# A change to a kernel

A Trainium2 kernel in raw Bass. Each change is traced through the code before it is run; then its result is given, and at the end why.

## The inputs

From the reference program:

~~~python
kernel_name = 'mk_seq_postln_d1_jaxref_r4_1a4246'
~~~

The reference program's inputs, by name, type and shape:

~~~text
L0_attn_hidden_states: float32 [16, 512, 256]
L0_attn_Wq: float32 [256, 256]
L0_attn_Wk: float32 [256, 256]
L0_attn_Wv: float32 [256, 256]
L0_attn_Wb: float32 [4, 256]
L0_attn_qconv_w: float32 [256, 4]
L0_attn_kconv_w: float32 [256, 4]
L0_attn_vconv_w: float32 [256, 4]
L0_attn_fir_short_w: float32 [4, 64, 3]
L0_attn_fir_long_w: float32 [4, 64, 63]
L0_attn_gate_w1: float32 [512, 288]
L0_attn_gate_b1: float32 [512]
L0_attn_gate_w2: float32 [16, 512]
L0_attn_log_temp: float32 [4]
L0_attn_base_bias: float32 [4, 4]
L0_attn_floor_raw: float32 [4, 4]
L0_attn_onorm_w: float32 [64]
L0_attn_Wo: float32 [256, 256]
L0_ffn_router_w: float32 [256, 8]
L0_ffn_router_b: float32 [8]
L0_ffn_we_gate: float32 [8, 256, 256]
L0_ffn_we_up: float32 [8, 256, 256]
L0_ffn_we_down: float32 [8, 256, 256]
~~~

## The kernel

This version passes the check below. Parts that the changes do not touch are left out, as marked.

~~~python
from contextlib import ExitStack
import concourse.bass as bass
from concourse import mybir
F32 = mybir.dt.float32
F32R = mybir.dt.float32r
BF16 = mybir.dt.bfloat16
U32 = mybir.dt.uint32
I32 = mybir.dt.int32
ALU = mybir.AluOpType
ACT = mybir.ActivationFunctionType
AX = mybir.AxisListType
P = 128
BATCH, SEQ, D = 16, 512, 256
HEADS, DH = 4, 64
TOKENS = BATCH * SEQ
TILES = TOKENS // P
TPB = SEQ // P
CH = D // P
PAIRS = BATCH // 2
PT = 2 * TPB
# ... lines 21 to 26 left out
def need(eng, sem, value):
    if isinstance(value, int) and value <= 0:
        return
    eng.wait_ge(sem, value)
def hold(eng, sem, value):
    need(eng, sem, value)
    if not isinstance(value, int):
        eng.nop(nofuse=True)
# ... lines 35 to 41 left out
def conv_and_fir(nc, t):
    G = BATCH * CH
    HALF = P // 2
    TB, RV, NF, XB, LAG = 8, 4, 3, 4, 4
    QUAD = OCT // 2
    OCTETS = D // OCT
    with ExitStack() as ctx:
        def sb(name, shape, dt=F32):
            return ctx.enter_context(nc.sbuf_tensor("A_" + name, shape, dt))
# ... lines 51 to 53 left out
        def sem(name):
            sems.append(nc.alloc_semaphore(name="A_" + name))
            return sems[-1]
# ... lines 57 to 107 left out
        with nc.Block() as block:
# ... lines 109 to 273 left out
            def _(dve):
                dve.wait_ge(weights_in, 48)
                def rest_taps(n):
                    dve.wait_ge(tap3, n + 1)
                    for k in range(1, TAPS):
                        need(dve, taps, 3 * n + k - 1)
                        nc.vector.scalar_tensor_tensor(
                            conv[:, n % 2, k:], ps_x[n % 2][:, :SEQ - k], cw[:, n % CH, 3 - k:4 - k],
                            conv[:, n % 2, k:], ALU.mult, ALU.add).then_inc(taps, 1)
                def short_middle(n):
                    u = n % 3
                    dve.wait_ge(sh_start, n + 1)
                    nc.vector.scalar_tensor_tensor(
                        sh_t[:, u, 1:], v_t[:, u, HALF:HALF + SEQ - 1], fw[:, n % CH, 1:2], sh_t[:, u, 1:],
                        ALU.mult, ALU.add).then_inc(sh_own, 1)
                def short_last(n):
# ... lines 290 to 295 left out
                    nc.vector.scalar_tensor_tensor(
                        sh_t[:, u, 2:], v_t[:, u, HALF:HALF + SEQ - 2], fw[:, n % CH, 0:1], sh_t[:, u, 2:],
                        ALU.mult, ALU.add).then_inc(sh_ready, 1)
# ... lines 299 to 320 left out
NEXP, TOPK = 8, 2
# ... lines 322 to 326 left out
HID_CH = GATE_HID // P
BLK = 32
# ... lines 329 to 335 stand in the diff
            for k in range(TOPK):
                c = (b * TPB + j) * TOPK + k
                pool.indirect_dma_start(t["xs_d"][:, :], bass.IndirectOffsetOnAxis(ap=slot_u[:, c:c + 1], axis=0),
                                        x1[:, b, j, :], None).then_inc(done, 16)
def delta_and_gate(nc, t, keep):
    with ExitStack() as ctx:
        def sb(name, shape, dt=F32):
            return ctx.enter_context(nc.sbuf_tensor("B_" + name, shape, dt))
        def ps(name, shape=(P, 512)):
            return ctx.enter_context(nc.psum_tensor("B_ps_" + name, list(shape), F32))
        def sem(name):
            return ctx.enter_context(nc.semaphore("B_" + name))
# ... lines 348 to 355 left out
        before = sb("before", [P, P], BF16); ones = sb("ones", [P, P], BF16)
# ... lines 357 to 373 left out
        sh = sb("sh", [P, 2, TPB, D]); lo = sb("lo", [P, 2, TPB, D]); x1, slot_u = keep["x1"], keep["slot_u"]
        hid = sb("hid", [P, HID_CH, SEQ])
        bnst = sb("bn", [P, PT, PATHS, HEADS, 6]); dm = sb("dm", [P, PT, STATS // 2]); gst = sb("gst", [P, PT, 3, STATS])
        st_t = sb("st_t", [3 * STATS, SEQ], F32R)
        lg = sb("lg", [P, UNITS, PATHS]); s32 = sb("s32", [P, UNITS]); r32 = sb("r32", [P, UNITS])
# ... lines 379 to 385 stand in the diff
        z1 = z
        xg = (xg_own[:], ru[:].rearrange("p k b h d -> p k (b h d)"))
# ... lines 388 to 391 left out
        X = [ps("x0"), ps("x1")]
# ... lines 393 to 414 left out
        weighed, mixd, mix = sem("values_weighed"), sem("mix_rest"), [sem(f"mix_dve{i}") for i in range(2)]
        sq_ok, rms_rt = sem("rms_squared"), sem("rms_rooted")
# ... lines 417 to 423 stand in the diff
        xd = t["xT"].rearrange("(c p) n -> p c n", p=P)
        tok = lambda n: t[n].rearrange("(t p) c -> p t c", p=P)
        POOL_C = 14 + 4 + 6
        SOLVE = 2 * (BLK - 2)
# ... lines 428 to 434 stand in the diff
            @block.sync
            def _(sp):
# ... lines 437 to 449 left out
                def load_xa(p):
                    hold(sp, beta_mm, p)
                    hold(sp, projected, 8 * p)
                    sp.dma_start(xa[:], xd[:, :, bass.ds(p * PTOK, PTOK)]).then_inc(xa_in, 16)
# ... lines 454 to 463 left out
                def load_x1(i):
                    hold(sp, scattered, 16 * PT * TOPK * i)
                    hold(sp, x1_out, 32 * i)
                    for b in range(2):
                        r = bass.ds(i * PT + b * TPB, TPB)
                        sp.dma_start(x1[:, b, :, 0:D], tok("x")[:, r, :]).then_inc(x_in[b], 16)
                def load_xg(i, b):
# ... lines 471 to 475 left out
                    sp.dma_start(xg[b], xd[:, :, bass.ds(i * PTOK + b * SEQ, SEQ)]).then_inc(xg_in[b], 16)
                def load_v(i):
                    hold(sp, mixd, 4 * i)
                    sp.dma_start(v_tok[:], tok("v_d")[:, bass.ds(i * PT, PT), :]).then_inc(v_in, 16)
# ... lines 480 to 509 left out
                def step(i, has_prev, has_next, has_after):
                    load_xg(i, 0)
                    if has_prev:
                        store_x1(i - 1)
                    load_xg(i, 1)
                    if has_next:
                        solve_dmas(i + 1)
                    if has_after:
                        load_xa(i + 2)
                    if has_next:
                        solved_dmas(i + 1)
                    if has_next:
                        load_v(i + 1)
                    load_x1(i)
                    if has_next:
                        load_paths(i + 1)
# ... lines 526 to 530 left out
                sp.wait_ge(r_out, 4 * PAIRS)
                for dst, name in ((keep["wg"], "we_gate"), (keep["wu"], "we_up"), (keep["wd"], "we_down")):
                    for e in range(NEXP):
                        sp.dma_start(dst[:, e], t[name][e].rearrange("(c p) n -> p c n", p=P)).then_inc(keep["experts_in"], 16)
                store_x1(PAIRS - 1)
                sp.wait_ge(x1_out, 32 * PAIRS)
            @block.gpsimd
            def _(pool):
# ... lines 539 to 545 left out
                pool.memset(x1[:], 0.0).then_inc(pool_c, 1)
# ... lines 547 to 561 left out
                pool.memset(m_acc[:], 0.0).then_inc(pool_c, 1)
# ... lines 563 to 573 left out
                def mask_at(p):
# ... lines 575 to 577 left out
                    flat = at_t.rearrange("p t h s -> p (t h) s")
                    pool.affine_select(out=flat, in_=flat, compare_op=ALU.is_ge, fill=0.0, base=0,
# ... lines 580 to 585 stand in the diff
                pool.memset(xf[:], 0.0).then_inc(pool_c, 1)
                pool.memset(s_bd[:], 0.0).then_inc(pool_c, 1)
# ... lines 588 to 590 left out
                def step(i, has_prev, has_next):
                    if has_next:
                        fill_blocks(i + 1)
                    if has_prev:
                        scatter(i - 1)
                    if has_next:
                        mask_at(i + 1)
# ... lines 598 to 601 left out
                pool.wait_ge(scattered, 16 * PT * TOPK * (PAIRS - 1))
            @block.tensor
            def _(pe):
# ... lines 605 to 829 left out
                def gate(i, b, has_prev, has_next):
                    half = 2 * i + b
                    if has_prev and not b:
                        pe.wait_ge(rt, RT * (i - 1) + 1)
                    pe.wait_ge(st_dve, ST * (i + 1))
                    for j in range(TPB):
                        w = nc.tensor.transpose(TR[0:3 * STATS, j * P:(j + 1) * P],
                                                gst[:, b * TPB + j].rearrange("p k s -> p (k s)"), ident[:])
                    w.then_inc(st_turned, 1)
                    pe.wait_ge(xg_in[b], 16 * (i + 1))
                    for c in range(HID_CH):
                        if b == 0 and c == 0:
                            pe.wait_ge(taps, 24 * (i + 2) if has_next else 24 * (i + 1))
                        if not (b == 0 and c < 2):
                            pe.wait_ge(gelu_ok, 4 * half + c - 1)
                        for k in range(CH):
                            mm(X[c % 2][:], w1x[:, k, c * P:(c + 1) * P], xg[b][:, k, :], start=k == 0, stop=False)
                        if c == 0:
                            pe.wait_ge(st_kept, half + 1)
                        mm(X[c % 2][:], w1s[:, c * P:(c + 1) * P], st_t[:], start=False, stop=True).then_inc(gate_mm, 1)
                        if has_next and b == 0 and c == 0:
                            turn_norms(i + 1, 1)
                        if has_prev and has_next and b == 0 and c == 1:
                            rank(i - 1)
                    pe.wait_ge(gelu_ok, 4 * (half + 1))
                    if b:
                        pe.wait_ge(raw_kept, half)
                    elif has_next:
                        for k in a_kept:
                            pe.wait_ge(k, 4 * (i + 2))
                    else:
                        pe.wait_ge(r_ub, 4 * (i + 1))
                    for c in range(HID_CH):
                        w = mm(B2[c * LANE:(c + 1) * LANE, :], w2[:, c, :], hid[:, c, :], start=True, stop=True)
                    w.then_inc(raw_mm, 1)
# ... lines 865 to 916 left out
                def rank(i):
                    pe.wait_ge(rt, RT * i + 7)
                    pe.wait_ge(rn_ok, 2 * min(i + 3, PAIRS) if isinstance(i, int) else 2 * (i + 3))
                    at, end = 2 * P, 2 * P + PT * NEXP
# ... lines 921 to 941 left out
                def step(i, has_prev, has_next):
                    if has_next:
                        project(i + 1, 0)
                        betas(i + 1)
                    merges(i)
                    pe.wait_ge(m_dve, 9 * (i + 1))
                    solve_rows(i, 0)
                    pe.wait_ge(m_act, 9 * (i + 1))
                    if has_prev:
                        turn_mix(i - 1)
                    recur(i, has_prev, has_next)
                    if has_next:
                        stage1b(i + 1, i - 1 if has_prev else None)
                    else:
                        router(i - 1)
                        turn_routes(i - 1)
                        rank(i - 1)
                    for b in range(2):
                        gate(i, b, has_prev, has_next)
                    if has_next:
                        at_first(i + 1)
                    for b in range(2):
                        turn_logits(i, b, has_prev, has_next)
                    if has_next:
                        at_rest(i + 1)
# ... lines 967 to 980 left out
            def _(act):
# ... lines 982 to 1055 left out
                def keep_at(p):
                    for n_ in range(PT):
                        jj, par = (1, 0, 3, 2)[n_ // 2], n_ % 2
                        act.wait_ge(at_mm, 8 * p + n_ + 1)
                        A(at_t[:, 2 * jj:2 * jj + 2, par::2, :],
                          (B2, B3, B4, B5)[2 * (jj % 2) + par][:].rearrange("p (t m s) -> p t m s", t=2, m=2),
                          ACT.Copy).then_inc(at_kept, 1)
                def merge(i, k):
                    c = lambda x: x.rearrange("p (u k) -> p u k", k=BLK)
                    c2 = lambda x: x.rearrange("p (u k) -> p u k", k=2 * BLK)
                    cp = lambda out, in_: A(out, in_, ACT.Copy).then_inc(m_act, 1)
# ... lines 1067 to 1086 left out
                def keep_u(i, s):
                    act.wait_ge(r_u, 4 * i + s + 1)
                    A(u_sb.rearrange("p b h d -> p (b h d)"), B2[:], ACT.Copy).then_inc(r_ub, 1)
                def keep_o(i):
                    for k in range(4):
# ... lines 1092 to 1095 left out
                        A(o_t[:, b, m, :], tails[m][:], ACT.Copy).then_inc(o_kept, 1)
                def recur(i, has_prev, has_next):
# ... lines 1098 to 1105 left out
                    for s in range(1, TPB):
# ... lines 1107 to 1111 left out
                        if has_prev and s == 3:
                            keep_x1(i - 1, 0)
                        keep_u(i, s)
                        if has_prev and s == 2:
                            apply_norm(i - 1)
                        if has_next and s == 3:
# ... lines 1118 to 1124 stand in the diff
                    A(st_t[:], TR[0:3 * STATS, :], ACT.Copy).then_inc(st_kept, 1)
                    need(act, raw_mm, half)
# ... lines 1127 to 1132 stand in the diff
                    half = 2 * i + b
                    act.wait_ge(mix[b], 7 * i + 4)
# ... lines 1135 to 1138 left out
                    A(s32[:, 16 * b:16 * b + 16], s32[:, 16 * b:16 * b + 16], ACT.Sqrt, bias=eps5[:, 0:1],
                      scale=1.0 / DH).then_inc(rms_rt, 1)
# ... lines 1141 to 1153 left out
                def merge_and_mix(i, has_next, has_after):
                    act.wait_ge(sm_dve, 11 * i + 4)
                    A(lg[:], lg[:], ACT.Exp).then_inc(sm_exp, 1)
# ... lines 1157 to 1180 left out
                def keep_x1(i, b):
                    act.wait_ge(wo_mm, 4 * (i + 1))
                    for m in range(CH):
                        act.wait_ge(x1_turned, 4 * i + 2 * b + m + 1)
                        A(o_t[:, b, m, :], tails[m][:], ACT.Copy).then_inc(x1_kept, 1)
# ... lines 1186 to 1197 left out
                def step(i, has_prev, has_next, has_after):
                    recur(i, has_prev, has_next)
                    if has_next:
                        stage1b(i + 1, i - 1 if has_prev else None)
# ... lines 1202 to 1208 stand in the diff
                step(0, False, True, True)
                with act.Fori(1, PAIRS - 2) as i:
                    step(i, True, True, True)
                step(PAIRS - 2, True, True, False)
                step(PAIRS - 1, True, False, False)
                keep_o(PAIRS - 1)
                root_norm(PAIRS - 1)
                apply_norm(PAIRS - 1)
# ... lines 1217 to 1222 stand in the diff
                dve.wait_ge(w_in, 16 * 19)
                V.memset(eps6[:], 1e-6).then_inc(dve_c, 1)
                V.memset(eps5[:], 1e-5).then_inc(dve_c, 1)
                V.tensor_scalar(wo[:], wo[:], onw[:, 0:1], None, ALU.mult).then_inc(dve_c, 1)
# ... lines 1227 to 1230 left out
                V.tensor_scalar(base8[:], iota8[:], float(CAP), None, ALU.mult).then_inc(dve_c, 1)
                dve.wait_ge(act_c, 3)
                V.tensor_scalar(floor16[:], floor16[:], 0.05, None, ALU.mult).then_inc(dve_c, 1)
                V.tensor_scalar(itemp[:], itemp[:], 1e-4, None, ALU.add).then_inc(dve_c, 1)
                dve.wait_ge(dve_c, 7)
                V.reciprocal(itemp[:], itemp[:]).then_inc(dve_c, 1)
                dve.wait_ge(w1_high, 1)
                low = slice(2 * STATS, 3 * STATS)
                V.tensor_tensor(w1s[low, :], w1_in[low], w1s[low, :], ALU.subtract).then_inc(dve_c, 1)
                dve.wait_ge(pool_c, POOL_C + 3)
                V.tensor_reduce(sel[:], ident[:].rearrange("p (c k) -> p k c", k=LANE)[:, 0:16, :], AX.X,
                                ALU.add).then_inc(dve_c, 1)
                def taps_of(p, g):
                    gg = g % 4
                    dve.wait_ge(tap3, 8 * p + g + 1)
                    for k in range(1, TAPS):
                        need(dve, taps, 24 * p + 3 * g + k - 1)
                        V.scalar_tensor_tensor(conv[:, g % 2, k:], X[g % 2][:, :SEQ - k],
                                               cw[:, g // 4, gg % CH, 3 - k:4 - k], conv[:, g % 2, k:],
                                               ALU.mult, ALU.add).then_inc(taps, 1)
# ... lines 1251 to 1255 left out
                def keep_k(p, j):
# ... lines 1257 to 1259 left out
                    V.tensor_tensor(
                        k_tok[:, b * TPB:(b + 1) * TPB, m * P:(m + 1) * P].rearrange("p t (h d) -> p t h d", d=DH),
                        (TR, B2)[j % 2][:].rearrange("p (t h d) -> p t h d", h=2, d=DH),
                        rk_.unsqueeze(3).to_broadcast([P, TPB, 2, DH]), ALU.mult).then_inc(k_kept, 1)
                def stage1b(p, last=None, first=False):
# ... lines 1265 to 1270 left out
                    V.tensor_scalar(beta[:], tanh, 0.5, 0.5, ALU.mult, ALU.add).then_inc(beta_ok, 1)
                    V.tensor_scalar(nbeta[:], tanh, -0.5, -0.5, ALU.mult, ALU.add).then_inc(beta_ok, 1)
# ... lines 1273 to 1502 left out
                def scale_mix(i, b):
                    r = r32[:, 16 * b:16 * b + 16]
                    dve.wait_ge(rms_rt, 2 * i + b + 1)
                    V.reciprocal(r, s32[:, 16 * b:16 * b + 16]).then_inc(mix[b], 1)
                    dve.wait_ge(mix[b], 7 * i + 6)
                    V.tensor_tensor(v3(lo[:, b]), v3(lo[:, b]), r.unsqueeze(2).to_broadcast([P, 16, DH]),
                                    ALU.mult).then_inc(mix[b], 1)
                def first_rows(i):
# ... lines 1511 to 1513 left out
                    V.tensor_tensor(r_sb, vv[:, :, 0], bb[:, :, 0, :].unsqueeze(3).to_broadcast([P, 2, HEADS, DH]),
                                    ALU.mult).then_inc(r_r, 1)
# ... lines 1516 to 1540 left out
                def add_out(i, b):
                    dve.wait_ge(x_in[b], 16 * (i + 1))
                    for j in range(2):
                        dve.wait_ge(wo_mm, 4 * i + 2 * b + j + 1)
                        V.tensor_tensor(x1[:, b, 2 * j:2 * j + 2, 0:D], x1[:, b, 2 * j:2 * j + 2, 0:D],
                                        tails[j][:].rearrange("p (t c) -> p t c", c=D), ALU.add).then_inc(ln, 1)
# ... lines 1547 to 1556 left out
                def scale_norm(i):
                    dve.wait_ge(ln_rt, i + 1)
                    V.reciprocal(rstd[:], rstd[:]).then_inc(ln, 1)
                    dve.wait_ge(ln, LN * i + 7)
# ... lines 1561 to 1567 stand in the diff
                    hold(dve, rt, c + 1)
                    dve.nop(nofuse=True)
                    for j in range(PT):
                        w = V.max(mx8[:, j], rl[:, j])
                    w.then_inc(rt, 1)
                    hold(dve, rt, c + 2)
                    dve.nop(nofuse=True)
                    for j in range(PT):
                        w = V.max_index(mi8[:, j], mx8[:, j], rl[:, j])
                    w.then_inc(rt, 1)
# ... lines 1578 to 1584 stand in the diff
                    dve.wait_ge(rt, c + 6)
                    o4 = oh[:].rearrange("p (t k) e -> p t k e", k=TOPK)
                    V.tensor_tensor(m_bf[:], o4[:, :, 0, :], o4[:, :, 1, :], ALU.add).then_inc(rt, 1)
                    xr = x1[:].rearrange("p b t c -> p (b t) c")
                    V.tensor_copy(xr[:, :, TOK2], tok2[:])
                    V.tensor_copy(xr[:, :, SECOND], ef[:].rearrange("p (t k) -> p t k", k=TOPK)[:, :, 1]).then_inc(carried, 1)
                    dve.wait_ge(carried, 2 * i + 1)
                    V.tensor_scalar(tok2[:], tok2[:], float(2 * PTOK), None, ALU.add).then_inc(carried, 1)
                def place(i):
                    c = RT * i
                    o4 = oh[:].rearrange("p (t k) e -> p t k e", k=TOPK)
                    dve.wait_ge(ranked, i + 1)
                    V.tensor_tensor(rk[:], SM[:, 2 * P:2 * P + PT * NEXP].rearrange("p (t e) -> p t e", e=NEXP),
                                    base8[:].unsqueeze(1).to_broadcast([P, PT, NEXP]), ALU.add).then_inc(rt, 1)
                    dve.wait_ge(rt, c + 8)
                    V.tensor_tensor(o4, o4, rk[:].unsqueeze(2).to_broadcast([P, PT, TOPK, NEXP]), ALU.mult).then_inc(rt, 1)
                    dve.wait_ge(rt, c + 9)
                    V.tensor_reduce(slot_f[:], oh[:], AX.X, ALU.add).then_inc(rt, 1)
                    dve.wait_ge(rt, c + 10)
                    dve.nop(nofuse=True)
                    V.tensor_copy(slot_u[:], slot_f[:]).then_inc(rt, 1)
                    V.tensor_reduce(m_sum[:], m_bf[:].rearrange("p t e -> p e t"), AX.X, ALU.add).then_inc(rt, 1)
                    dve.wait_ge(rt, c + 12)
                    V.tensor_tensor(m_acc[:], m_acc[:], m_sum[:], ALU.add).then_inc(rt, 1)
# ... lines 1609 to 1616 left out
                def step(i, has_prev, has_next, has_after):
                    recur(i, has_prev, has_next)
                    if has_next:
                        stage1b(i + 1, i - 1 if has_prev else None)
                        solver(i + 1)
                    else:
                        choose(i - 1)
                        stats(i)
                        place(i - 1)
                    merge_and_mix(i, has_next, has_after)
# ... lines 1627 to 1638 left out
EXTRA = NEXP
NMOE = TOKENS * TOPK // P + EXTRA
SPARE = NEXP * CAP
GU = 2 * D
def experts_and_combine(nc, t, keep):
    with ExitStack() as ctx:
        def sb(name, shape, dt=F32):
            return ctx.enter_context(nc.sbuf_tensor("C_" + name, shape, dt))
        def ps(name):
# ... lines 1648 to 1654 stand in the diff
        w_parts = parts("w", [P, wide + narrow])
        wgu = [w[:, 0:wide].rearrange("p (e c n) -> p e c n", e=NEXP, c=CH) for w in w_parts]
# ... lines 1657 to 1659 left out
        ident = sb("ident", [P, P]); ones = sb("ones", [P, P], BF16); zero = sb("zero", [P, NEXP + EXTRA, ROW]); inowhere = sb("inowhere", [P, NEXP + EXTRA], I32)
        i8 = sb("i8", [P, NEXP], I32); it = sb("it", [P, NMOE], I32); i64 = sb("i64", [P, TILES], I32)
        ip = sb("ip", [P, 1], I32)
        f8 = sb("f8", [P, NEXP]); ft = sb("ft", [P, NMOE]); f64 = sb("f64", [P, TILES]); fp = sb("fp", [P, 1])
        cnt = sb("cnt", [P, NEXP]); gt = sb("gt", [P, NEXP, TILES]); tiles = sb("tiles", [P, NEXP])
        below = sb("below", [P, NEXP, NEXP]); tbase = sb("tbase", [P, NEXP]); tend = sb("tend", [P, NEXP])
# ... lines 1666 to 1674 stand in the diff
        YB = 10
        FRONT = 12
        spent = [w[:].bitcast(F32) for w in w_parts]
        per_part = (wide + narrow) // (G4 * TOPK * D)
        def gx(g):
            if g < FRONT:
                flat = keep["area"][:, g * G4 * D:(g + 1) * G4 * D]
            else:
                at = (YB - per_part) * G4 * TOPK * D + (g - FRONT) * G4 * D
                flat = spent[1][:, at:at + G4 * D]
            return flat.rearrange("p (t c) -> p t c", t=G4)
        def gy(g):
            part, at = divmod(g % YB, per_part)
            return spent[part][:, at * G4 * TOPK * D:(at + 1) * G4 * TOPK * D].rearrange("p (t c) -> p t c", t=G4)
        lbn = sb("lbn", [P, 2, G4, 6]); mv = sb("mv", [P, 2, G4, 2]); rstd = sb("rstd", [P, 2, G4]); shift = sb("shift", [P, 2, G4])
        eps = sb("eps", [P, 1])
        ps_x = [ps(f"x{i}") for i in range(2)]; ps_g = [ps(f"g{i}") for i in range(2)]
        ps_a = [ps(f"a{i}") for i in range(2)]; ps_y = [ps(f"y{i}") for i in range(2)]
# ... lines 1693 to 1699 stand in the diff
        a_turned, a_kept, y_mm, y_kept = (sem(n) for n in ("a_turned", "a_kept", "y_mm", "y_kept"))
# ... lines 1701 to 1707 stand in the diff
        with nc.Block() as block:
            @block.sync
            def _(sp):
                sp.wait_ge(zero_ok, 4)
                for k in range(EXTRA):
                    sp.dma_start(xs[SPARE + k * P:SPARE + (k + 1) * P, :], zero[:, NEXP + k]).then_inc(spare_ok, 16)
                sp.wait_ge(pads_ok, 1)
                for e in range(NEXP):
                    row = sp.value_load(pad_i[0:1, e:e + 1], min_val=0, max_val=NEXP * CAP - P)
                    sp.dma_start(xs[bass.ds(row, P), :], zero[:, e]).then_inc(zeroed, 16)
                sp.wait_ge(rest, 16 * PT * TOPK)
                sp.wait_ge(tiles_ok, 2)
                sp.wait_ge(zeroed, 16 * NEXP)
# ... lines 1721 to 1727 stand in the diff
                    load(q, q)
                with sp.Fori(1, NMOE // XB) as i:
                    for q in range(XB):
# ... lines 1731 to 1737 stand in the diff
                for g in range(YB):
                    load_y(g)
                for g in range(FRONT, groups):
                    sp.dma_start(gx(g), tok("x1_d")[:, g * G4:(g + 1) * G4, :]).then_inc(gx_in[g - FRONT], 16)
                for g in range(YB, groups):
                    load_y(g)
            @block.gpsimd
            def _(pool):
                pool.iota(i8[:], [[1, NEXP]], base=0, channel_multiplier=0).then_inc(pool_c, 1)
                pool.iota(it[:], [[1, NMOE]], base=0, channel_multiplier=0).then_inc(pool_c, 1)
                pool.iota(i64[:], [[P, TILES]], base=0, channel_multiplier=0).then_inc(pool_c, 1)
                pool.iota(ip[:], [[0, 1]], base=0, channel_multiplier=1).then_inc(pool_c, 1)
                pool.iota(inowhere[:], [[P, NEXP + EXTRA]], base=TOPK * TOKENS, channel_multiplier=1).then_inc(pool_c, 1)
# ... lines 1751 to 1755 left out
                def scatter(j, u, q):
                    hold(pool, dest_ok, j + 1)
                    hold(pool, y_kept, j + 1)
                    pool.indirect_dma_start(t["y_d"][:, :], bass.IndirectOffsetOnAxis(ap=dest[:, q:q + 1], axis=0),
                                            yb[:, u], None).then_inc(y_out[u], 16)
# ... lines 1761 to 1763 left out
                for u in range(2):
                    pool.wait_ge(y_out[u], 16 * NMOE // 2)
            @block.tensor
            def _(pe):
                mm = nc.tensor.matmul
                pe.wait_ge(zero_ok, 1)
                mm(ps_y[0][:, 0:NEXP], ones[:], m_acc[:], start=True, stop=True).then_inc(counted, 1)
# ... lines 1771 to 1808 left out
                def step(j, q):
                    u = q % 2
                    e, e_down = experts(j)
                    if not isinstance(j, int) or j > 2:
                        down(j - 3, 1 - u, e_down)
                    if not isinstance(j, int) or j + 1 < NMOE:
                        turn_x(j + 1, (q + 1) % XB)
                    if not isinstance(j, int) or j > 1:
                        turn_act(j - 2, u)
                    gate_up(j, u, e)
# ... lines 1819 to 1829 left out
            def _(act):
                A = nc.scalar.activation
                act.wait_ge(w_in, 16 * 3 * NEXP)
# ... lines 1833 to 1840 stand in the diff
                    A(xt[0][:, u].rearrange("p c n -> p (c n)"), ps_x[u][:, 0:D], ACT.Copy).then_inc(x_kept, 1)
                def keep_a(j, u):
                    act.wait_ge(a_turned, j + 1)
                    need(act, y_mm, j - 1)
                    A(avt[0][:, u].rearrange("p c n -> p (c n)"), ps_a[u][:, 0:D], ACT.Copy).then_inc(a_kept, 1)
                def silu(j, u):
# ... lines 1847 to 1883 stand in the diff
                def norm(g):
                    act.wait_ge(scaled, 2 * (g + 1))
                    for j in range(G4):
                        w = A(gx(g)[:, j], gx(g)[:, j], ACT.Identity, bias=shift[:, g % 2, j:j + 1],
                              scale=rstd[:, g % 2, j:j + 1])
                    w.then_inc(normed, 1)
                def store(g):
                    act.wait_ge(normed, g + 1)
                    act.dma_start(tok("out")[:, g * G4:(g + 1) * G4, :], gx(g)).then_inc(out_ok, 16)
# ... lines 1893 to 1901 left out
            def _(dve):
                V = nc.vector
                count = [0]
                def then(ins):
                    ins.then_inc(idx, 1)
                    count[0] += 1
                    dve.wait_ge(idx, count[0])
# ... lines 1909 to 1919 left out
                V.tensor_copy(zero[:, :, TOK2], inowhere[:]).then_inc(zero_ok, 1)
                V.memset(zero[:, :, SECOND:SECOND + 1], -1.0).then_inc(zero_ok, 1)
# ... lines 1922 to 1924 left out
                V.tensor_copy(pad_i[:], pad[:]).then_inc(pads_ok, 1)
# ... lines 1926 to 1936 left out
                then(V.tensor_scalar(exc[:], ex[:], float(NEXP - 1), None, ALU.min))
                then(V.tensor_copy(exb[:, 0:3], exc[:, 0:3]))
                then(V.scalar_tensor_tensor(exb[:, 3:NMOE], exc[:, 0:NMOE - 3], float(NEXP), exc[:, 3:NMOE], ALU.mult, ALU.add))
                V.tensor_copy(ex_i[:], exb[:]).then_inc(tiles_ok, 1)
                then(V.tensor_tensor(ge[:], ge[:], bc(tiles[:], 1, s), ALU.mult))
                then(V.tensor_reduce(tb[:], ge[:], AX.X, ALU.add))
# ... lines 1943 to 1955 stand in the diff
                    V.tensor_tensor(av[:, u], sg[:, u], ps_g[u][:, D:GU], ALU.mult).then_inc(act_ok, 1)
                def low_x(j, u):
# ... lines 1958 to 1960 left out
                    V.tensor_tensor(flat(xt[1]), ps_x[u][:, 0:D], flat(xt[0]), ALU.subtract).then_inc(x_low, 1)
                def low_a(j, u):
# ... lines 1963 to 1965 left out
                    V.tensor_tensor(flat(avt[1]), ps_a[u][:, 0:D], flat(avt[0]), ALU.subtract).then_inc(a_low, 1)
                def place(j, q):
                    u = q % 2
                    dve.wait_ge(x_in[q], 4 * (j - q) + 16)
                    if not isinstance(j, int) or j > 3:
# ... lines 1971 to 1976 stand in the diff
                    V.tensor_tensor(w_parts[1][:, piece], keep["area"][:, piece], w_parts[0][:, piece],
                                    ALU.subtract).then_inc(w_low, 1)
# ... lines 1979 to 1981 left out
                def step(j, k):
                    if not isinstance(j, int) or j + 1 < NMOE:
                        low_x(j + 1, (k + 1) % 2)
                    if not isinstance(j, int) or j > 1:
                        low_a(j - 2, k % 2)
                    gated(j, k % 2)
                    place(j - 1, (k + 3) % 4)
                for j in range(1, 7):
                    step(j, j % 4)
                with dve.Fori(1, NMOE // 4 - 1) as i:
                    for k in range(4):
                        step(4 * i + 3 + k, (3 + k) % 4)
                step(NMOE - 1, 3)
                place(NMOE - 1, 3)
                for j in (NMOE - 2, NMOE - 1):
# ... lines 1997 to 2003 stand in the diff
                        dve.wait_ge(gx_in[g - FRONT], 16)
# ... lines 2005 to 2021 stand in the diff
                    dve.wait_ge(rooted, g + 1)
                    V.reciprocal(rstd[:, u], rstd[:, u]).then_inc(scaled, 1)
                    dve.wait_ge(scaled, 2 * g + 1)
                    V.scalar_tensor_tensor(shift[:, u], mv[:, u, :, 0], -1.0, rstd[:, u], ALU.mult, ALU.mult).then_inc(scaled, 1)
# ... lines 2026 to 2030 left out
def post_norm_layer(nc, t):
# ... lines 2032 to 2039 left out
    with ExitStack() as ctx:
        def sb(name, shape, dt=F32):
            return ctx.enter_context(nc.sbuf_tensor(name, shape, dt))
        area = sb("area", [P, 3 * UNITS * P])
        wgu = area[:, 0:NEXP * CH * GU].rearrange("p (e c n) -> p e c n", e=NEXP, c=CH)
        wd = area[:, NEXP * CH * GU:NEXP * CH * (GU + D)].rearrange("p (e c n) -> p e c n", e=NEXP, c=CH)
        keep = {
# ... lines 2047 to 2053 stand in the diff
def kernel(**inputs):
    import numpy as np
# ... lines 2056 to 2088 left out
~~~

## The check

Each version is built for the chip and then run in the instruction-level simulator with its race detector on. The run must end, and the outputs must be finite and agree with the reference within bounds. A version can fail by a data race, a semaphore race, a deadlock, NaN or inf, wrong values, a read of memory that it has not written, or a refusal by the build. The simulator fills memory that was never written with NaN and refuses most reads of bytes that still belong to an earlier tile. The race detector takes semaphore waits and drains, with what follows from them, as order. Queue order serves between TensorE's matmuls and transposes, except in the row-tile case below; on another engine it does not order a compute instruction's write after an earlier compute instruction's read, whatever the distance. It also counts as data races, when nothing orders them, two engines on one PSUM bank and 32-partition quadrant, reads included; two matmuls from different row tiles of one tiling mode into one bank and quadrant; and two Pool instructions in which different Q7 cores both read or both write the same 16 partitions, the cores being counted from each operand's start partition. A wait on an engine's compute instruction covers its earlier compute instructions. Most reads of SBUF or PSUM bytes last written under another tensor's name are refused, padding included.

## Change 1, to the kernel above

~~~diff
--- before.py
+++ after.py
@@ -329,7 +329,7 @@
 NBLK = P // BLK
 UNITS = PT * HEADS
 ROW = D + 8
-TOK2, SECOND = D, D + 1
+TOK2, SECOND, LEAN = D, D + 1, D + 2
 def dispatch(pool, t, x1, slot_u, done):
     for b in range(2):
         for j in range(TPB):
@@ -379,7 +379,7 @@
         o_t = sb("o_t", [P, 2, CH, SEQ])
         lbn = sb("lbn", [P, PT, 6]); mv = sb("mv", [P, PT, 2]); rstd = sb("rstd", [P, PT]); shift = sb("shift", [P, PT])
         rl = sb("rl", [P, PT, NEXP]); mx8 = sb("mx8", [P, PT, 8]); mi8 = sb("mi8", [P, PT, 8], U32)
-        ef = sb("ef", [P, PT * TOPK]); oh = sb("oh", [P, PT * TOPK, NEXP])
+        ef = sb("ef", [P, PT * TOPK]); lead = sb("lead", [P, PT]); oh = sb("oh", [P, PT * TOPK, NEXP])
         m_bf = sb("m_bf", [P, PT, NEXP], BF16); m_sum = sb("m_sum", [P, NEXP])
         tok2 = sb("tok2", [P, PT]); slot_f = sb("slot_f", [P, PT * TOPK])
         rk = sb("rk", [P, PT, NEXP])
@@ -417,7 +417,7 @@
         o_turned, o_kept, wo_mm = sem("o_turned"), sem("o_kept"), sem("wo_mm")
         ln, ln_rt, x1_ok = sem("ln_dve"), sem("ln_rooted"), sem("x1_normed")
         x1_turned, x1_kept, rt_mm = sem("x1_turned"), sem("x1_kept"), sem("router_mm")
-        rt, ranked, carried = sem("route_dve"), sem("ranked"), sem("carried")
+        rt, ranked, carried, leaned = sem("route_dve"), sem("ranked"), sem("carried"), sem("leaned")
         w1_high = sem("w1_high")
         rt_kept, rt_turned = sem("routes_kept"), sem("routes_turned")
         scattered, x1_out = sem("scattered"), sem("x1_out")
@@ -428,7 +428,7 @@
         FILLS = 6
         LN, RT, ST = 8, 13, 10
         tails = (TR, B3)
-        top2, m_acc = keep["top2"], keep["m_acc"]
+        m_acc = keep["m_acc"]
         def hp(h):
             return slice((h % 2) * DH, (h % 2 + 1) * DH)
         with nc.Block() as block:
@@ -580,6 +580,7 @@
                                        pattern=[[0, UNITS], [1, P]], channel_multiplier=-1).then_inc(at_masked, 1)
                 def scatter(i):
                     pool.wait_ge(rt, RT * (i + 1))
+                    pool.wait_ge(leaned, i + 1)
                     pool.nop(nofuse=True)
                     dispatch(pool, t, x1, slot_u, scattered)
                 pool.memset(mt[:], 0.0).then_inc(pool_c, 1)
@@ -1118,7 +1119,10 @@
                             root_squares(i + 1, 0)
                         if has_prev and s == 3:
                             keep_x1(i - 1, 1)
-                def gate(i, b):
+                def lean(i):
+                    act.wait_ge(rt, RT * i + 5)
+                    A(x1[:].rearrange("p b t c -> p (b t) c")[:, :, LEAN], lead[:], ACT.Tanh, scale=0.5).then_inc(leaned, 1)
+                def gate(i, b, has_prev):
                     half = 2 * i + b
                     act.wait_ge(st_turned, half + 1)
                     need(act, gate_mm, 4 * half)
@@ -1127,6 +1131,8 @@
                     for c in range(HID_CH):
                         act.wait_ge(gate_mm, 4 * half + c + 1)
                         A(hid[:, c, :], X[c % 2][:], ACT.Gelu, bias=b1[:, c:c + 1]).then_inc(gelu_ok, 1)
+                        if has_prev and b == 0 and c == 1:
+                            lean(i - 1)
                     act.wait_ge(raw_mm, half + 1)
                     A(raw_logits[:, b, :], B2[:], ACT.Copy).then_inc(raw_kept, 1)
                 def rms(i, b):
@@ -1202,7 +1208,7 @@
                     else:
                         keep_routes(i - 1)
                     for b in range(2):
-                        gate(i, b)
+                        gate(i, b, has_prev)
                     if has_next:
                         keep_at(i + 1)
                     merge_and_mix(i, has_next, has_after)
@@ -1217,6 +1223,7 @@
                 for b in range(2):
                     keep_x1(PAIRS - 1, b)
                 keep_routes(PAIRS - 1)
+                lean(PAIRS - 1)
             @block.vector
             def _(dve):
                 V = nc.vector
@@ -1561,7 +1568,6 @@
                     V.scalar_tensor_tensor(shift[:], mv[:, :, 0], -1.0, rstd[:], ALU.mult, ALU.mult).then_inc(ln, 1)
                 def choose(i):
                     c = RT * i
-                    at = bass.ds(i * (PT * TOPK), PT * TOPK)
                     dve.wait_ge(rt_turned, i + 1)
                     V.tensor_tensor(rl[:], TR[:, 2 * P:4 * P].rearrange("p (t r) -> p t r", r=LANE)[:, :, 0:NEXP],
                                     rb[:].unsqueeze(1).to_broadcast([P, PT, NEXP]), ALU.add).then_inc(rt, 1)
@@ -1578,7 +1584,8 @@
                     hold(dve, rt, c + 3)
                     dve.nop(nofuse=True)
                     V.tensor_copy(ef[:].rearrange("p (t k) -> p t k", k=TOPK), mi8[:, :, 0:TOPK]).then_inc(rt, 1)
-                    V.tensor_copy(top2[:, at].rearrange("p (t k) -> p t k", k=TOPK), mx8[:, :, 0:TOPK]).then_inc(rt, 1)
+                    need(dve, leaned, i)
+                    V.tensor_tensor(lead[:], mx8[:, :, 1], mx8[:, :, 0], ALU.subtract).then_inc(rt, 1)
                     dve.wait_ge(rt, c + 4)
                     V.tensor_tensor(oh[:], ef[:].unsqueeze(2).to_broadcast([P, PT * TOPK, NEXP]),
                                     iota8[:].unsqueeze(1).to_broadcast([P, PT * TOPK, NEXP]), ALU.is_equal).then_inc(rt, 1)
@@ -1648,7 +1655,7 @@
             return ctx.enter_context(nc.psum_tensor("C_ps_" + name, [P, 512], F32))
         def sem(name):
             return ctx.enter_context(nc.semaphore("C_" + name))
-        top2, m_acc = keep["top2"], keep["m_acc"]
+        m_acc = keep["m_acc"]
         def parts(name, shape):
             return [sb(f"{name}_{x}", shape, F32R) for x in ("high", "low")]
         wide, narrow = NEXP * CH * GU, NEXP * CH * D
@@ -1666,9 +1673,9 @@
         ge = sb("ge", [P, NMOE, NEXP]); ex = sb("ex", [P, NMOE]); tb = sb("tb", [P, NMOE])
         xrow = sb("xrow", [P, NMOE]); xrow_i = sb("xrow_i", [P, NMOE], I32); ex_i = sb("ex_i", [P, NMOE], I32); exc = sb("exc", [P, NMOE]); exb = sb("exb", [P, NMOE])
         pad = sb("pad", [P, NEXP]); pad_i = sb("pad_i", [P, NEXP], I32)
-        ev = sb("ev", [P, TILES]); wts = sb("wts", [P, TILES, TOPK]); den = sb("den", [P, TILES])
+        share = sb("share", [P, 4]); even = sb("even", [P, 4])
         XB = 4
-        xb = sb("xb", [P, XB, ROW]); dest = sb("dest", [P, 4], U32); xt = parts("xt", [P, 2, CH, P]); sg = sb("sg", [P, 2, D]); av = sb("av", [P, 2, D])
+        xb = sb("xb", [P, XB, ROW]); dest = sb("dest", [P, 4], U32); shared = sem("shared"); xt = parts("xt", [P, 2, CH, P]); sg = sb("sg", [P, 2, D]); av = sb("av", [P, 2, D])
         avt = parts("avt", [P, 2, CH, P]); yb = sb("yb", [P, 2, D])
         G4 = 4
         groups = TILES // G4
@@ -1693,7 +1700,7 @@
         w_in, pool_c, idx, counted = keep["experts_in"], sem("pool_const"), sem("tables"), sem("counted")
         tiles_ok, pads_ok, dest_ok = sem("tiles_ok"), sem("pads_ok"), sem("dest_ok")
         zero_ok, normed, rest = sem("zero_ok"), sem("normed"), sem("last_rows")
-        exps, zeroed, spare_ok = sem("gate_exp"), sem("pads_zeroed"), sem("spare_zeroed")
+        zeroed, spare_ok = sem("pads_zeroed"), sem("spare_zeroed")
         x_in = [sem(f"x_in{i}") for i in range(XB)]; w_high, w_low, x_low, a_low = sem("w_high"), sem("w_low"), sem("x_low"), sem("a_low")
         y_out = [sem(f"y_out{i}") for i in range(2)]
         x_turned, x_kept, gu_mm, silu_ok, act_ok = (sem(n) for n in ("x_turned", "x_kept", "gu_mm", "silu_ok", "act_ok"))
@@ -1701,7 +1708,7 @@
         gy_in = [sem(f"gy_in{i}") for i in range(YB)]; front_in, gx_in = sem("front_in"), [sem(f"gx_in{i}") for i in range(groups - FRONT)]
         fin, rooted, scaled = sem("final_dve"), sem("final_rooted"), sem("final_scaled")
         out_ok = sem("out")
-        FIN = 4 * G4
+        FIN = 2 + 2 * G4
         xs = t["xs_d"]
         ytok = t["y_d"][0:TOPK * TOKENS].rearrange("(t p k) c -> p t (k c)", p=P, k=TOPK)
         tok = lambda n: t[n].rearrange("(t p) c -> p t c", p=P)
@@ -1721,7 +1728,7 @@
                 sp.wait_ge(spare_ok, 16 * EXTRA)
                 def load(j, q):
                     hold(sp, x_turned, j - XB + 1)
-                    hold(sp, dest_ok, j - XB + 1)
+                    hold(sp, shared, 3 * (j - XB + 1))
                     row = sp.value_load(xrow_i[0:1, bass.ds(j, 1)], min_val=0, max_val=SPARE + (EXTRA - 1) * P)
                     sp.dma_start(xb[:, q], xs[bass.ds(row, P), :]).then_inc(x_in[q], 16)
                 for q in range(XB):
@@ -1731,7 +1738,7 @@
                         load(XB * i + q, q)
                 def load_y(g):
                     if g >= YB:
-                        sp.wait_ge(fin, FIN * (g - YB) + 2 * G4)
+                        sp.wait_ge(fin, FIN * (g - YB) + 2)
                     sp.dma_start(gy(g), ytok[:, g * G4:(g + 1) * G4, :]).then_inc(gy_in[g % YB], 16)
                 for u in range(2):
                     sp.wait_ge(y_out[u], 16 * NMOE // 2)
@@ -1833,8 +1840,6 @@
                 for k in range(WP):
                     piece = slice(k * (wide + narrow) // WP, (k + 1) * (wide + narrow) // WP)
                     A(w_parts[0][:, piece], keep["area"][:, piece], ACT.Copy).then_inc(w_high, 1)
-                act.wait_ge(pads_ok, 2)
-                A(ev[:], ev[:], ACT.Exp).then_inc(exps, 1)
                 def keep_x(j, u):
                     act.wait_ge(x_turned, j + 1)
                     need(act, gu_mm, j - 1)
@@ -1847,37 +1852,37 @@
                     act.wait_ge(gu_mm, j + 1)
                     need(act, act_ok, j - 1)
                     A(sg[:, u], ps_g[u][:, 0:D], ACT.Silu).then_inc(silu_ok, 1)
-                def keep_y(j, u):
+                def keep_y(j, u, q):
                     act.wait_ge(y_mm, j + 1)
                     if not isinstance(j, int) or j > 1:
                         act.wait_ge(y_out[u], 8 * (j - u))
-                    A(yb[:, u], ps_y[u][:, 0:D], ACT.Copy).then_inc(y_kept, 1)
-                def step(j, u):
+                    act.wait_ge(shared, 3 * (j + 1))
+                    A(yb[:, u], ps_y[u][:, 0:D], ACT.Copy, scale=share[:, q:q + 1]).then_inc(y_kept, 1)
+                def step(j, q):
+                    u = q % 2
                     if not isinstance(j, int) or j + 1 < NMOE:
                         keep_x(j + 1, 1 - u)
                     if not isinstance(j, int) or j > 1:
                         keep_a(j - 2, u)
                     silu(j, u)
                     if not isinstance(j, int) or j > 1:
-                        keep_y(j - 2, u)
+                        keep_y(j - 2, u, (q + 2) % 4)
                 keep_x(0, 0)
                 keep_x(1, 1)
                 silu(0, 0)
                 for j in range(1, 4):
-                    step(j, j % 2)
+                    step(j, j % 4)
                 act.wait_ge(w_low, WP)
                 for g in range(FRONT):
                     act.dma_start(gx(g), tok("x1_d")[:, g * G4:(g + 1) * G4, :]).then_inc(front_in, 16)
-                    step(2 * g + 4, 0)
-                    step(2 * g + 5, 1)
-                with act.Fori(FRONT + 2, NMOE // 2 - 1) as i:
-                    step(2 * i, 0)
-                    step(2 * i + 1, 1)
-                for j in (NMOE - 2, NMOE - 1):
-                    step(j, j % 2)
+                    step(2 * g + 4, 2 * g % 4)
+                    step(2 * g + 5, (2 * g + 1) % 4)
+                with act.Fori(FRONT // 2 + 1, NMOE // 4) as i:
+                    for q in range(4):
+                        step(4 * i + q, q)
                 for j in (NMOE - 2, NMOE - 1):
                     keep_a(j, j % 2)
-                    keep_y(j, j % 2)
+                    keep_y(j, j % 2, j % 4)
                 def root(g):
                     act.wait_ge(fin, FIN * (g + 1))
                     A(rstd[:, g % 2], mv[:, g % 2, :, 1], ACT.Sqrt, bias=eps[:, 0:1]).then_inc(rooted, 1)
@@ -1943,13 +1948,6 @@
                 then(V.tensor_tensor(tb[:], ft[:], tb[:], ALU.subtract))
                 then(V.tensor_scalar(xrow[:], ex[:], float(CAP), None, ALU.mult))
                 V.scalar_tensor_tensor(xrow_i[:], tb[:], float(P), xrow[:], ALU.mult, ALU.add).then_inc(tiles_ok, 1)
-                t2 = top2[:].rearrange("p (t k) -> p t k", k=TOPK)
-                V.tensor_tensor(ev[:], t2[:, :, 1], t2[:, :, 0], ALU.subtract).then_inc(pads_ok, 1)
-                dve.wait_ge(exps, 1)
-                then(V.tensor_scalar(den[:], ev[:], 1.0, None, ALU.add))
-                then(V.reciprocal(den[:], den[:]))
-                then(V.tensor_copy(wts[:, :, 0], den[:]))
-                then(V.tensor_tensor(wts[:, :, 1], ev[:], den[:], ALU.mult))
                 def gated(j, u):
                     dve.wait_ge(silu_ok, j + 1)
                     need(dve, a_turned, j - 1)
@@ -1971,6 +1969,11 @@
                         dve.wait_ge(y_out[u], 8 * (j - u) - 16)
                     V.scalar_tensor_tensor(dest[:, q:q + 1], xb[:, q, SECOND:SECOND + 1], ex[:, bass.ds(j, 1)],
                                            xb[:, q, TOK2:TOK2 + 1], ALU.is_equal, ALU.add).then_inc(dest_ok, 1)
+                    V.tensor_scalar(even[:, q:q + 1], xb[:, q, LEAN:LEAN + 1], -0.5, 0.5, ALU.mult, ALU.add).then_inc(shared, 1)
+                    V.scalar_tensor_tensor(share[:, q:q + 1], xb[:, q, SECOND:SECOND + 1], ex[:, bass.ds(j, 1)],
+                                           xb[:, q, LEAN:LEAN + 1], ALU.is_equal, ALU.mult).then_inc(shared, 1)
+                    dve.wait_ge(shared, 3 * j + 2)
+                    V.tensor_tensor(share[:, q:q + 1], share[:, q:q + 1], even[:, q:q + 1], ALU.add).then_inc(shared, 1)
                 for k in range(WP):
                     piece = slice(k * (wide + narrow) // WP, (k + 1) * (wide + narrow) // WP)
                     dve.wait_ge(w_high, k + 1)
@@ -1997,7 +2000,6 @@
                     low_a(j, j % 2)
                 def combine(g):
                     c, u = FIN * g, g % 2
-                    wt = wts[:].rearrange("p t k -> p (t k)")
                     if g < FRONT:
                         dve.wait_ge(front_in, 16 * FRONT)
                     else:
@@ -2005,17 +2007,14 @@
                     dve.wait_ge(gy_in[g % YB], 16 * (g // YB + 1))
                     for k in range(TOPK):
                         if k:
-                            dve.wait_ge(fin, c + G4)
-                        for j in range(G4):
-                            at = (g * G4 + j) * TOPK + k
-                            V.scalar_tensor_tensor(gx(g)[:, j], gy(g)[:, j, k * D:(k + 1) * D], wt[:, at:at + 1],
-                                                   gx(g)[:, j], ALU.mult, ALU.add).then_inc(fin, 1)
+                            dve.wait_ge(fin, c + 1)
+                        V.tensor_tensor(gx(g), gx(g), gy(g)[:, :, k * D:(k + 1) * D], ALU.add).then_inc(fin, 1)
+                    dve.wait_ge(fin, c + 2)
                     for j in range(G4):
-                        dve.wait_ge(fin, c + G4 + j + 1)
                         V.bn_stats(lbn[:, u, j], gx(g)[:, j]).then_inc(fin, 1)
                     need(dve, normed, g - 1)
                     for j in range(G4):
-                        dve.wait_ge(fin, c + 2 * G4 + j + 1)
+                        dve.wait_ge(fin, c + 2 + j + 1)
                         V.bn_aggr(mv[:, u, j], lbn[:, u, j]).then_inc(fin, 1)
                 def combined(g):
                     u = g % 2
@@ -2047,7 +2046,7 @@
             "area": area, "wgu": wgu, "wg": wgu[:, :, :, 0:D], "wu": wgu[:, :, :, D:GU], "wd": wd,
             "experts_in": ctx.enter_context(nc.semaphore("experts_in")),
             "x1": sb("x1", [P, 2, TPB, ROW]), "slot_u": sb("slot_u", [P, PT * TOPK], U32),
-            "top2": sb("top2", [P, TILES * TOPK]), "m_acc": sb("m_acc", [P, NEXP], BF16),
+            "m_acc": sb("m_acc", [P, NEXP], BF16),
         }
         delta_and_gate(nc, t, keep)
         experts_and_combine(nc, t, keep)
~~~

### Trace

1. Hunks in order.
- Constants: `LEAN = D + 2`, inside `ROW = D + 8`.
- Phase B buffers: `lead` [P, 8]. Semaphore `leaned`. `top2` gone.
- Pool `scatter` gains a wait on `leaned`.
- ACT gains `lean(i)`, called in `gate(i, 0)` after c == 1, and once at the tail.
- DVE `choose`: the `top2` copy becomes a subtract into `lead`, with `need(dve, leaned, i)`.
- Phase C: `share`, `even` [P, 4], semaphore `shared`. `ev`, `wts`, `den`, `exps` removed.
- SP `load` holds on `shared`. `load_y` and `FIN` change.
- ACT: Exp removed, `keep_y` scales by `share`, `step(j, q)` replaces `step(j, u)`, and the loops are re-cut.
- DVE `place` gains three instructions. `combine` uses plain adds.
- `keep` loses `top2`.

2. Arithmetic. With d = l1 - l0 and T = tanh(d/2), the second share is 0.5 + 0.5T and the first is 0.5 - 0.5T. `even` = -0.5T + 0.5. `share` = (SECOND == ex)·T + even, which gives 0.5 + 0.5T for the second expert and 0.5 - 0.5T otherwise. The old pair e/(1+e) and 1/(1+e) is the same. Values are right.

3. `rt` count per pair: rl 1, max 2, max_index 3, ef 4, lead 5, oh 6, m_bf 7, rk 8, product 9, slot_f 10, slot_u 11, m_sum 12, m_acc 13. `RT` = 13 holds. `lean` waits `RT * i + 5`, exactly the write of `lead`. `mx8` was written at c+2, and `hold(dve, rt, c + 3)` stands before the read.

4. Can DVE overwrite `lead` under ACT's read? `choose(i)` waits `leaned` >= i, so `lean(i-1)` is over. `lean(i-1)` sits in ACT's step i, and `choose(i)` in DVE's step i+1, or in the tail for 7. ACT's wait in `gate(i, 0)` needs `choose(i-1)`, which DVE runs in step i; its new wait needs only `lean(i-2)` from ACT's step i-1, and its wait on `rt_turned` needs `keep_routes(i-1)`, which ACT runs before `gate(i, 0)`. No cycle. The calls give lean 0 to 6 in steps 1 to 7, and `lean(PAIRS - 1)` gives 7.

5. Does the LEAN write meet the scatter of the pair before? `lean(i)` follows `rt`, hence `choose(i)`, hence `add_out(i)` with `x_in[b]`, hence `load_x1(i)`, which held `scattered` at `16 * PT * TOPK * i`. Scatters 0 to i-1 are complete. Scatter(i) waits `leaned` >= i+1. TOK2, SECOND and LEAN are three separate words. Closed both ways. The last dispatch is in left-out lines of phase C, where `slot_u` and TOK2 rely on the same block end.

6. `xb[..., LEAN]` comes from whole rows of `xs`. Pads and spares come from `zero`; the line that fills its first columns is left out, so it is not judged.

7. `place(j, q)`. `shared` goes to 3j+1 (even), 3j+2 (share), 3j+3 (sum). The wait `3 * j + 2` covers both inputs of the sum. Reuse of `even[q]` at j after its read at j-4: `place(j-1)` waited shared >= 3j-1, above the 3j-9 of that read. Reuse of `share[q]` after ACT's `keep_y(j-4)`: the wait `y_out[u], 8 * (j - u) - 16` covers scatter j-4, which held `y_kept` at j-3. At j = 4 this is y_out[0] >= 16, one scatter. Ordered.

8. SP `load(j)` holds `shared` at 3(j-3): place(j-4) finished all reads of `xb[q]`, the `dest` instruction included, as an earlier DVE one. At j = 4 the value is 3; for j < 4 it is at most 0 and is skipped.

9. `keep_y(j)` waits `shared` >= 3(j+1), from `place(j)`. ACT step(j) runs `keep_y(j-2)`; DVE runs `place(j-2)` in its step j-1, which needs only `silu(j-1)` and ACT's earlier work. No cycle. The scale is a [P, 1] operand, a form the ACTIVATE takes. The Trainium skill does not name a restriction for Copy.

10. `combine`: 2 adds + 4 stats + 4 aggregates = 10 = `FIN` (2 + 2·4). `load_y` waits FIN·(g-10)+2, past both reads of `gy`. Stats wait c+2, and aggregate j waits c+2+j+1, its own stats. Counts agree. With the Exp gone, the printed waits on `pads_ok` need only 1, which the `pad_i` copy gives.

11. ACT loops. NMOE = 8192·2/128 + 8 = 136. Static steps: j = 1, 2, 3, then for g = 0..11 steps 2g+4 and 2g+5, so 4..27. The slots 2g % 4 and (2g+1) % 4: g = 0 gives 0, 1 for j = 4, 5; g = 1 gives 2, 3 for 6, 7. Right. Then `act.Fori(FRONT // 2 + 1, NMOE // 4)` = Fori(7, 34).

12. Is the end exclusive? SP's `Fori(1, NMOE // XB)` = (1, 34) loads 4i+q; exclusive gives up to 135, exactly NMOE - 1. DVE's Fori(1, 33) gives 7..134, followed by static `step(NMOE - 1, 3)`. Exclusive. So ACT's loop covers 28 at i = 7 and 132..135 at i = 33.

13. A middle trip, i = 20, q = 1: j = 81; keep_x(82, 0), keep_a(79, 1), silu(81, 1), keep_y(79, 1, 3). 79 % 4 = 3. Right.

14. Last trip, i = 33, q = 3: j is a loop expression, not an int. The guard is `if not isinstance(j, int) or j + 1 < NMOE`, so its first half is true and `keep_x(j + 1, 1 - u)` is emitted. At run time that is keep_x(136, 0): `act.wait_ge(x_turned, j + 1)` asks for x_turned >= 137. The old code ran 134 and 135 as Python ints after Fori(14, 67), so the guard dropped that call at 135.

15. Can `x_turned` reach 137? It counts one per tile. PE's `step` guards `turn_x(j + 1)` the same way; its loop is left out. A tile 136 would need a fifth-slot load beyond the 136 that SP issues: x_in[0] ends at 34·16 = 544, while tile 136 would need 4·136 + 16 = 560. The passing version ended, so PE turned just 136 tiles; PE is not touched. ACT stops at 137 for ever.

16. Consequence: silu(135) follows that wait in ACT's step, so DVE `gated(135)` waits for `silu_ok` 136, later y tiles never come, and SP's `y_out` wait never ends.

17. Weighing. Ordering, counts and arithmetic of the new share path close. The re-cut ACT loop swallowed the statically guarded last steps, and the wait for tile 137 is met on every schedule. No earlier data or semaphore race was found before it. The forecast is a hang in the expert phase.

Verdict before the run: it deadlocks (chance of passing: 3 in 100).

### Result

The version deadlocked.

~~~text
DeadlockException: Deadlock detected!
simulate(): machine quiescent with 5 timeline(s) still parked — deadlock:
  The program has branches, so an instruction said to be still to come may never run.
  Core 0: ACT is stuck at I-11080 (EventSemaphore, just before kernel.py:1846): C_x_turned (Sem213) is 136 and must be >= 137. Everything found on this core that adds to it has run; PE I-10419 (Matmult, kernel.py:1786) is the last in program order.
  Core 0: SP is stuck at I-9585 (EventSemaphore, just before kernel.py:1742): C_y_out0 (Sem211) is 1072 and must be >= 1088. PL I-9687 (DMACopy, kernel.py:1766) adds 16 on each pass of its loop, and PL is stuck in that loop at I-9693; 1 more instruction would add to it.
  Core 0: DVE is stuck at I-11546 (EventSemaphore, just before kernel.py:1964): C_a_kept (Sem219) is 133 and must be >= 134. ACT I-11025 (Activation, kernel.py:1850) adds 1 on each pass of its loop, and ACT is stuck in that loop at I-11080; 5 more instructions would add to it.
  Core 0: PL is stuck at I-9693 (EventSemaphore, just before kernel.py:1766): C_y_kept (Sem221) is 133 and must be >= 134. ACT I-11040 (Activation, kernel.py:1860) adds 1 on each pass of its loop, and ACT is stuck in that loop at I-11080; 5 more instructions would add to it.
  Core 0: PE is stuck at I-10531 (EventSemaphore, just before kernel.py:1795): C_a_low (Sem210) is 133 and must be >= 134. DVE I-11547 (TensorTensor, kernel.py:1964) would add 1, but comes 1 instruction after I-11546, where DVE is stuck; 2 more instructions would add to it.
~~~

## Trying a fix

Step 14 finds it: ACT's `C_x_turned` at 136, awaited at 137, is `keep_x(136, 0)` in trip 33 of `act.Fori(FRONT // 2 + 1, NMOE // 4)`. The last four steps need Python integers, so that `j + 1 < NMOE` drops that call. The other four stuck engines follow from it.

~~~diff
--- before.py
+++ after.py
@@ -1878,7 +1878,9 @@
                     step(2 * g + 4, 2 * g % 4)
                     step(2 * g + 5, (2 * g + 1) % 4)
-                with act.Fori(FRONT // 2 + 1, NMOE // 4) as i:
+                with act.Fori(FRONT // 2 + 1, NMOE // 4 - 1) as i:
                     for q in range(4):
                         step(4 * i + q, q)
+                for j in range(NMOE - 4, NMOE):
+                    step(j, j % 4)
                 for j in (NMOE - 2, NMOE - 1):
                     keep_a(j, j % 2)
~~~

The loop now covers tiles 28 to 131 and the static steps 132 to 135, so each tile runs once and the largest wait on `x_turned` is 136. Slots stay `j % 4`, and `keep_y` of 134 and 135 remains in the tail. No buffer or semaphore is added. What could still fail is the combine phase, which the hang hid; its count of 10 per group and its waits agree on recounting. Chance of passing: 91 in 100.

The patched version passed the check.

The pass confirms that the split ends ACT's loop in time and that the share path agrees with the reference; it was not run on a chip. The patch cures the fault and adds no order. It gives up only the folding of the last four steps into the loop. "The last four steps need Python integers" asks too much: only step 135 needs one, and the other three go with it because the loop takes four a trip.

## Why change 1 failed

The rule comes from the code: a guard written `not isinstance(j, int) or ...` is settled when the kernel is built, and on a loop expression it is true on every trip, the last one included. Before the change Fori(14, 67) ended at tile 133, and 134 and 135 ran as Python integers, so the guard dropped the lookahead. A chip would hang too: the Trainium skill lists unsatisfiable semaphore waits as a cause of hangs (chip not run).

The trace in hindsight. The forecast was right. Steps 12 to 14 decided it.

Step 16 is false in "DVE `gated(135)` waits for `silu_ok` 136". DVE's step(135) runs `low_a(133, 1)` first, and the message has it stopped there at `C_a_kept` 133, needing 134.

Step 15 is false in "a fifth-slot load": there are four slots, and tile 136 would use slot 0, as its own 560 on x_in[0] assumes. Step 17 names the wrong tile in "the wait for tile 137": the wait is for a count of 137, which is tile 136.

Step 15 inferred PE's turn count from a left-out loop, and the message settles it at 136. Step 5 rested partly on left-out ordering, and step 6 left the filling of `zero` open. The patched version carries the same share path and passes the check.

To carry over. When statically unrolled last steps are folded into a device loop, evaluate every `isinstance(j, int)` guard on the last trip: a lookahead such as tile `j + 1` is then emitted unconditionally and may wait for a tile that nobody produces.
